# A change to a kernel

A Trainium2 kernel in raw Bass. Each change is traced through the code before it is run; then its result is given, and at the end why.

## The inputs

From the reference program:

~~~python
kernel_name = 'mk_pixart_resid_d2_seqx_r4_76b3ec'
~~~

The reference program's inputs, by name, type and shape:

~~~text
x: float32 [1, 2048, 256]
ctx_1024: float32 [1, 1601, 256]
condB_tau: float32 [1]
fside_BxS2_0: float32 [1, 1601]
condB_pt: float32 [1]
_lenS2: int32 [1]
L0_xcond_Wq: float32 [256, 256]
L0_xcond_bq: float32 [256]
L0_xcond_Wk: float32 [256, 256]
L0_xcond_bk: float32 [256]
L0_xcond_Wv: float32 [256, 256]
L0_xcond_bv: float32 [256]
L0_xcond_Wo: float32 [256, 256]
L0_xcond_bo: float32 [256]
L0_ffn_router_w: float32 [8, 256]
L0_ffn_router_b: float32 [8]
L0_ffn_expert_w: float32 [8, 256, 256]
L0_ffn_expert_b: float32 [8, 256]
L1_xcond_W_a: float32 [256, 256]
L1_xcond_W_c: float32 [256, 512]
L1_ffn_slot_init: float32 [64, 256]
L1_ffn_w1: float32 [512, 128]
L1_ffn_b1: float32 [128]
L1_ffn_w2: float32 [128, 64]
L1_ffn_b2: float32 [64]
L1_ffn_tau: float32 [1]
L1_ffn_Wih: float32 [768, 256]
L1_ffn_Whh: float32 [768, 256]
L1_ffn_bih: float32 [768]
L1_ffn_bhh: float32 [768]
L1_ffn_wq: float32 [256, 64]
L1_ffn_bq: float32 [64]
L1_ffn_wk: float32 [256, 64]
L1_ffn_bk: float32 [64]
L1_ffn_wv: float32 [256, 256]
L1_ffn_bv: float32 [256]
L1_ffn_ln_g: float32 [256]
L1_ffn_ln_b: float32 [256]
L1_ffn_wvp: float32 [256, 256]
L1_ffn_bvp: float32 [256]
L1_ffn_wo: float32 [256, 256]
L1_ffn_bo: float32 [256]
~~~

## The kernel

This version passes the check below. Parts that the changes do not touch are left out, as marked.

~~~python
from contextlib import ExitStack
import concourse.bass as bass
from concourse import mybir
F32 = mybir.dt.float32
BF16 = mybir.dt.bfloat16
I32 = mybir.dt.int32
ALU = mybir.AluOpType
ACT = mybir.ActivationFunctionType
AX = mybir.AxisListType
P = 128
T, D = 2048, 256
S = 1601
H, E = 16, 16
KT = D // P
CT = 512
NC = T // CT
TT = CT // P
HG = 4
NG = H // HG
ST = (S + P - 1) // P
LAST = S - (ST - 1) * P
NX = 8
NE = 2 * TT * NX // 4
W = 256
NS, TOPK = 64, 8
DQ, DH = 64, 128
QUARTERS = 4
SPLIT = (S + QUARTERS - 1) // QUARTERS
QUARTER_START = [min(q * SPLIT, S - SPLIT) for q in range(QUARTERS)]
UNITS = TT * HG * QUARTERS
SLOTS = NG * ST
LEAD = 14
SHIFT = 1
BIG = 1.0e9
PART_GROUPS = ((0, 0, 3), (3, 1, 2), (5, 2, 1))
DELTA_ROW = 96
MAX_ROW = 99
ROWS = 101
START = ([("L", 0), ("K", 0), ("T", 0), ("Q", 0), ("L", 1), ("K", 1)] + [("V", i) for i in range(4)] + [("K", 2)]
         + [("V", i) for i in range(4, 8)] + [("K", 3)] + [("V", i) for i in range(8, ST)]
         + [("T", 1), ("L", 2), ("Q", 1), ("M", 0), ("T", 2), ("L", 3), ("Q", 2), ("T", 3), ("W", 0), ("Q", 3)])
BLOCKS = [step for step in START if step[0] in "KQ"]
JOBS = (["y0", "y1", "t1a", "t1b", "router"] + [f"e{i}" for i in range(4)] + ["gateT"] + [f"e{i}" for i in range(4, 8)]
        + ["gb0", "gb1"] + [f"e{i}" for i in range(8, 16)]
        + ["t2a", "t2b", "score0", "score1", "aTa", "aTb", "z0", "z1", "t3a", "t3b", "h", "logits", "slots", "alphaT"])
JOB = {name: i for i, name in enumerate(JOBS)}
USES = len(JOBS) // 2
assert len(JOBS) % 2 == 0
def need(eng, sem, value):
    if not (isinstance(value, int) and value <= 0):
        eng.wait_ge(sem, value)
def units_of(k):
    per = NG * UNITS
    return [divmod(UNITS + LEAD + v, UNITS) for v in range(per * k // SLOTS, per * (k + 1) // SLOTS)]
def max_end(k):
    return next((j for j, u in units_of(k % SLOTS) if u == UNITS - 1), None)
def rows_of(st):
    return LAST if st == ST - 1 else P
def build(nc, io):
    with ExitStack() as ctx:
        def sb(name, shape, dt=F32):
            return ctx.enter_context(nc.sbuf_tensor(name, shape, dt))
        def ps(name, shape, dt=F32):
            return ctx.enter_context(nc.psum_tensor(name, shape, dt))
        def sem(name):
            return ctx.enter_context(nc.semaphore(name))
        q_parts = nc.dram_tensor("q_parts", (3, D, T + CT), BF16, kind="Internal").ap()
        k_parts = nc.dram_tensor("k_parts", (3, D, S), BF16, kind="Internal").ap()
        x3_dram = nc.dram_tensor("x3", (T, D), F32, kind="Internal").ap().rearrange("(a p) d -> p a d", p=P)
        x_dram = io["x"].rearrange("(a p) d -> p a d", p=P)
        xres = sb("xres", [P, TT, D])
        kst_raw = sb("k_stack", [P, H * S // 2 + 8])
        kst = kst_raw[:, 0:H * S // 2].bitcast(BF16).rearrange("p (h s) -> p h s", h=H)
        qst = sb("q_stack", [P, NG, HG, CT], BF16)
        v_sb = sb("v_heads", [P, ST, H, 32])
        probs_raw = sb("probs", [P, 2 * HG * CT])
        probs = probs_raw[:].rearrange("p (b h t) -> p b h t", b=2, h=HG)
# ... lines 78 to 98 left out
        rest = work2[:].rearrange("p t w -> p (t w)").rearrange("p (m n) -> p m n", m=2)
        ident = sb("ident", [P, P])
        z_pick = sb("z_pick", [P, HG])
        z_inv = sb("z_inv", [P, TT * HG])
# ... lines 103 to 136 left out
        mx = sb("mx", [P, QUARTERS, HG * TT])
        mxc = sb("mxc", [P, HG * TT])
        mrow = sb("mrow", [HG * TT, 2, P], BF16)
# ... lines 140 to 158 left out
        def late(n_rows, *shape):
            n = 1
            for x in shape:
                n *= x
            a = kst_raw[0:n_rows, at[0]:at[0] + n]
            at[0] += n
            assert at[0] <= H * S // 2
            if len(shape) == 2:
                a = a.rearrange("p (a b) -> p a b", a=shape[0])
            return a
# ... lines 169 to 184 left out
        ps_m = ps("ps_m", [P, 4, CT])
        ps_o = ps("ps_o", [P, CT])
        ps_x = ps("ps_x", [P, CT])
# ... lines 188 to 204 left out
        q_loaded = [sem(f"q_loaded{g}") for g in range(NG)]
# ... lines 206 to 209 left out
        def bank(job):
            return ps_m[:, 2 + JOB[job] % 2, :]
        def bank_free(eng, job, c):
            need(eng, bank_taken[JOB[job] % 2], USES * c + JOB[job] // 2)
        def filled(mm, job):
            mm.then_inc(bank_filled[JOB[job] % 2], 1)
        def wait_filled(eng, job, c):
            eng.wait_ge(bank_filled[JOB[job] % 2], USES * c + JOB[job] // 2 + 1)
        def taken(ins, job):
            ins.then_inc(bank_taken[JOB[job] % 2], 1)
        def wait_taken(eng, job, c):
            eng.wait_ge(bank_taken[JOB[job] % 2], USES * c + JOB[job] // 2 + 1)
# ... lines 222 to 250 left out
        N_CONST = 16 * len(const_loads)
        N_FILL = 16 * (len(wo_loads) + len(eb_loads))
        k_cols = [(i * CT, min(CT, S - i * CT)) for i in range((S + CT - 1) // CT)]
        N_BLOCKS = len(BLOCKS)
        def block_cols(kind, i):
            return k_cols[i][1] if kind == "K" else CT
        def wait_stored(eng, b, m):
            eng.wait_ge(parts_stored[b % 2][m], 16 * (b // 2 + 1))
        def load_q(eng, g, chunk):
            for j, part, n in PART_GROUPS:
                for i in range(n):
                    src = q_parts[part, HG * E * g:HG * E * (g + 1), bass.ds(chunk * CT, CT)]
                    eng.dma_start(qst[16 * (j + i):16 * (j + i) + 16, g, :, :], src.rearrange("(h e) t -> e h t", h=HG))\
                       .then_inc(q_loaded[g], 16)
        @block.sync
        def _(sp):
            def load_w(i, name):
                sp.dma_start(wqkv[:, i], io[name].rearrange("(k p) n -> p k n", p=P)).then_inc(w_loaded[i], 16)
            def load_ctx(i):
                at_col, n = k_cols[i]
                sp.dma_start(ctxT[:, :, at_col:at_col + n],
                             io["ctxT"].rearrange("(k p) s -> p k s", p=P)[:, :, at_col:at_col + n])\
                  .then_inc(ctx_loaded[i], 16)
# ... lines 274 to 280 left out
            load_ctx(2)
            load_ctx(3)
            for dst, src in const_loads:
                sp.dma_start(dst, src).then_inc(s["ld_const"], 16)
            sp.wait_ge(s["consts_set"], 1)
            for r in (MAX_ROW, MAX_ROW + 1):
                sp.dma_start(kst[r:r + 1, :, :], ones_sb[0:H, 0:S]).then_inc(s["ld_k"], 16)
            for g in range(NG):
                sp.dma_start(qst[DELTA_ROW:DELTA_ROW + 3, g, :, :], ones_sb[0:3, :]).then_inc(s["ld_ones"], 16)
            def store(b, kind, i):
                at_col, n = k_cols[i] if kind == "K" else (CT * i, CT)
                dst = k_parts if kind == "K" else q_parts
                for m in range(KT):
                    sp.wait_ge(s["blk_parts"], KT * b + m + 1)
                    sp.dma_start(dst[:, P * m:P * m + P, at_col:at_col + n].rearrange("a p n -> p a n"),
                                 part_bufs[b % 2][:, m, :, 0:n]).then_inc(parts_stored[b % 2][m], 16)
            def gather_k(b, i):
                at_col, n = k_cols[i]
                for m in range(KT):
                    wait_stored(sp, b, m)
                for j, _, copies in PART_GROUPS:
                    for a in range(copies):
                        sp.dma_start(kst[16 * (j + a):16 * (j + a) + 16, :, at_col:at_col + n],
                                     k_parts[a, :, at_col:at_col + n].rearrange("(h e) s -> e h s", h=H))\
                          .then_inc(s["ld_k"], 16)
            for b, (kind, i) in enumerate(BLOCKS):
                store(b, kind, i)
                if b and BLOCKS[b - 1][0] == "K":
                    gather_k(b - 1, BLOCKS[b - 1][1])
                if b == 4:
                    sp.wait_ge(s["delta_parts"], 1)
                    for a in range(3):
                        sp.dma_start(kst[DELTA_ROW + a:DELTA_ROW + a + 1, :, :], delta3[:, a, :]).then_inc(s["ld_delta_k"], 16)
                if b == 5:
                    sp.wait_ge(s["ld_delta_k"], 48)
                    for g in range(3):
                        load_q(sp, g, 0)
                    sp.dma_start(q_parts[:, :, T:T + CT], q_parts[:, :, 0:CT]).then_inc(s["q0_copied"], 16)
            sp.wait_ge(s["fills_set"], 1)
            for dst, src in wo_loads + eb_loads:
                sp.dma_start(dst, src).then_inc(s["ld_fill"], 16)
            for b in (N_BLOCKS - 2, N_BLOCKS - 1):
                for m in range(KT):
                    wait_stored(sp, b, m)
            sp.wait_ge(s["q0_copied"], 16)
            sp.wait_ge(s["blk_psum"], KT * N_BLOCKS)
            for k in range(KT):
                sp.dma_start(expert_w[:, k, :], io["expert_wT"][k]).then_inc(s["ld_expert"], 16)
            sp.wait_ge(s["mrow_ready"], 1)
            def load_m(g):
                for a in range(2):
                    sp.dma_start(qst[MAX_ROW + a:MAX_ROW + a + 1, g, :, :], mrow[:, a, :]).then_inc(m_loaded[g], 16)
            def store_x3(c):
                sp.wait_ge(s["x3_ready"], c + 1)
                sp.dma_start(x3_dram[:, bass.ds(c * TT, TT), :], xres[:]).then_inc(s["x3_stored"], 16)
            def chunk_loads(c, behind):
                for g in range(NG):
                    sp.wait_ge(s["mrow_ready"], NG * c + g + 2)
                    load_m((g + 1) % NG)
                    load_q(sp, (g + 3) % NG, c if g == 0 else c + 1)
                    if g == NG - 1:
                        if behind:
                            store_x3(c - 1)
                            sp.wait_ge(s["x3_stored"], 16 * c)
                        sp.dma_start(xres[:], x_dram[:, bass.ds(c * TT, TT), :]).then_inc(s["x_loaded"], 16)
            load_m(0)
            chunk_loads(0, False)
            with sp.Fori(1, NC) as c:
                chunk_loads(c, True)
            store_x3(NC - 1)
            for dst, src in slot_loads:
# ... lines 352 to 358 left out
            for g in range(NG):
                sp.wait_ge(q_loaded[g], 96 * (NC + (g < 3)))
            sp.wait_ge(m_loaded[0], 32 * (NC + 1))
            sp.wait_ge(s["out_stored"], 16 * NC)
        LN_SLOTS = (7, 28, 37)
        @block.gpsimd
        def _(pool):
# ... lines 366 to 372 left out
            def rsqrt(n):
                pool.wait_ge(s["var_ready"], n)
                pool.tensor_tensor(var_e[:], mv[:, :, 1], eps[:], ALU.add)
                pool.drain()
                pool.tensor_tensor(rstd[:], var_e[:], neg_half[:], ALU.pow).then_inc(s["rstd_ready"], 1)
# ... lines 378 to 380 left out
            pool.wait_ge(s["ld_delta"], 16)
            pool.tensor_scalar(delta_a, delta_a, E ** -0.5, None, ALU.mult)
            pool.drain()
            pool.tensor_copy(delta3[:, 0, :], delta_a)
# ... lines 385 to 393 left out
            pool.drain()
            pool.tensor_tensor(delta3[:, 2, :], delta_b, delta3[:, 1, :], ALU.subtract).then_inc(s["delta_parts"], 1)
            pool.memset(wo_pad[:], 0.0)
            pool.memset(eb[:], 0.0).then_inc(s["fills_set"], 1)
# ... lines 398 to 400 left out
            def repeat_z(c, g):
                pool.wait_ge(s["z_inverted"], NG * c + g + 1)
                z_wide = z_inv[:].unsqueeze(2).broadcast_to((P, TT * HG, 32))
                pool.tensor_tensor(z_sb[:].rearrange("p (a e) -> p a e", e=32), z_wide,
                                   one[:].unsqueeze(2).broadcast_to((P, TT * HG, 32)), ALU.mult)\
                    .then_inc(s["z_repeated"], 1)
            def behind(c, k):
                if k == 4:
                    pool.wait_ge(s["x_loaded"], 16 * (c + 1))
                    pool.tensor_tensor(xres[:], xres[:], bo0[:].unsqueeze(1).broadcast_to((P, TT, D)), ALU.add)\
                        .then_inc(s["xres_ready"], 1)
                if k in LN_SLOTS:
                    rsqrt(NC + 3 * c + LN_SLOTS.index(k) + 1)
            def chunk(c, first):
                for k in range(SLOTS):
                    g, st = k // ST, k % ST
                    if st == 3 and (g or not first):
                        repeat_z(c, g - 1)
                    if not first:
                        behind(c - 1, k - SHIFT)
# ... lines 421 to 431 left out
        def _(act):
# ... lines 433 to 438 left out
            for i, name in enumerate(("L0_bq", "L0_bk")):
                act.dma_start(qk_bias[:, i, :], io[name].rearrange("(k p) -> p k", p=P),
                              allow_slow_non_contiguous=True).then_inc(s["ld_cond"], 16)
            act.dma_start(delta_a, io["fside"].partition_broadcast(H)).then_inc(s["ld_delta"], 16)
            def block_hi(b, kind, i):
                n = block_cols(kind, i)
                bias, scale = (qk_bias[:, 1, :], 1.0) if kind == "K" else (qk_bias[:, 0, :], tau[:, 2:3])
                for m in range(KT):
                    act.wait_ge(s["blk_psum"], KT * b + m + 1)
                    if b:
                        act.wait_ge(s["blk_parts"], KT * (b - 1) + m + 1)
                    act.activation(q32[:, m, 0:n], ps_e[m][:, 0:n], ACT.Identity, bias=bias[:, m:m + 1], scale=scale)
                    if b >= 2:
                        wait_stored(act, b - 2, m)
                    act.activation(part_bufs[b % 2][:, m, 0, 0:n], ps_e[m][:, 0:n], ACT.Identity,
                                   bias=bias[:, m:m + 1], scale=scale).then_inc(s["blk_hi"], 1)
            act.wait_ge(s["masks_ready"], 1)
            for kind, i in START:
                if kind in "KQ":
                    block_hi(BLOCKS.index((kind, i)), kind, i)
                if kind == "T":
                    act.wait_ge(s["xnT_psum"], i + 1)
                    act.copy(xnT[:], ps_m[:, 2:4, :]).then_inc(s["xnT_ready"], 1)
                if kind == "T" and i + 2 < NC:
                    act.dma_start((xa, xb)[i % 2][:], x_dram[:, TT * (i + 2):TT * (i + 3), :]).then_inc(x_start[i % 2], 16)
# ... lines 464 to 470 left out
            def exps(c, k):
                n = rows_of(k % ST)
                need(act, s["pv_done"], SLOTS * c + k - 1)
                for h in range(HG):
                    act.wait_ge(s["qk_ready"], SLOTS * HG * c + HG * k + h + 1)
                    act.activation(probs[0:n, k % 2, h, :], ps_e[h % 2][0:n, :], ACT.Exp).then_inc(s["exp_done"], 1)
            def take_o(c, g):
                act.wait_ge(s["pv_done"], SLOTS * c + ST * (g + 1))
                need(act, s["att_ready"], NG * c + g)
                act.copy(o_raw[:], ps_o[:]).then_inc(s["o_taken"], 1)
            def take_xnT(names, c):
                for k, name in enumerate(names):
                    wait_filled(act, name, c)
                    taken(act.copy(xnT[:, k, :], bank(name)), name)
            def behind(c, k):
# ... lines 486 to 521 left out
                if k == 44:
                    wait_filled(act, "alphaT", c)
                    taken(act.copy(alphaT[0:NS, bass.ds(c * CT, CT)], bank("alphaT")[0:NS, :]), "alphaT")
            def chunk(c, first):
                for k in range(SLOTS):
                    g, st = k // ST, k % ST
                    if st == 1 and (g or not first):
                        take_o(c, g - 1)
                    exps(c, k)
                    if not first:
                        behind(c - 1, k - SHIFT)
            chunk(0, True)
            with act.Fori(1, NC) as c:
                chunk(c, False)
            take_o(NC, -1)
            for k in range(SLOTS):
                behind(NC - 1, k)
            act.wait_ge(s["p_rz"], 1)
            act.activation(rz, rz, ACT.Sigmoid).then_inc(s["p_sig"], 1)
            act.wait_ge(s["p_npre"], 1)
            act.activation(gate_n, gate_n, ACT.Tanh).then_inc(s["p_n"], 1)
            act.wait_ge(s["p_nmax"], 1)
            act.activation(att_s, ps_x[0:NS, 0:NS], ACT.Exp, bias=small[:, 2:3], scale=DQ ** -0.5,
                           accum_out=small[:, 3:4]).then_inc(s["p_exp"], 1)
        @block.tensor
        def _(pe):
            def project(b, kind, i):
                at_col, n = k_cols[i] if kind == "K" else (0, CT)
                src, w = (ctxT, 0) if kind == "K" else (xnT, 2)
                if i == 0:
                    pe.wait_ge(w_loaded[w], 16)
                if kind == "K":
                    pe.wait_ge(ctx_loaded[i], 16)
                else:
                    pe.wait_ge(s["xnT_ready"], i + 1)
                for m in range(KT):
                    if b:
                        pe.wait_ge(s["blk_hi"], KT * (b - 1) + m + 1)
                    for k in range(KT):
                        mm = pe.matmul(ps_e[m][:, 0:n], wqkv[:, w, k, P * m:P * m + P], src[:, k, at_col:at_col + n],
                                       start=(k == 0), stop=(k == KT - 1))
                    mm.then_inc(s["blk_psum"], 1)
            pe.wait_ge(s["ld_early"], 32)
            for kind, i in START:
                if kind in "KQ":
                    project(BLOCKS.index((kind, i)), kind, i)
                if kind == "T":
                    pe.wait_ge(s["xn_ready"], i + 1)
                    for k in range(KT):
                        for t in range(TT):
                            mm = pe.transpose(ps_m[:, 2 + k, P * t:P * t + P], xn[:, t, P * k:P * k + P], ident[:])
                    mm.then_inc(s["xnT_psum"], 1)
                if kind == "V":
                    n = rows_of(i)
                    if i == 0:
                        pe.wait_ge(w_loaded[1], 16)
                    if i >= 2:
                        pe.wait_ge(s["v_taken"], i - 1)
                    for k in range(KT):
                        mm = pe.matmul(ps_m[0:n, i % 2, 0:D], ctxT[:, k, P * i:P * i + n], wqkv[:, 1, k, :],
                                       start=(k == 0), stop=(k == KT - 1))
                    mm.then_inc(s["v_psum"], 1)
                if kind == "M":
                    pe.wait_ge(s["ld_const"], N_CONST)
                    pe.wait_ge(s["mean_ready"], 1)
                    for k in range(KT):
                        mm = pe.matmul(ps_x[:, 0:1], w1[:, KT + k, :], slot_mean[:, k:k + 1],
                                       start=(k == 0), stop=(k == KT - 1))
                    mm.then_inc(s["hb_psum"], 1)
                if kind == "W":
                    pe.wait_ge(s["ld_encwin"], 16)
                    pe.wait_ge(s["hb_ready"], 1)
                    for m in range(KT):
                        for k in range(KT):
                            pe.matmul(ps_x[:, W * m:W * m + W], wa[:, k, P * m:P * m + P], enc_win[:, k, :],
                                      start=(k == 0), stop=(k == KT - 1))
                    for m in range(KT):
                        for k in range(KT):
                            mm = pe.matmul(ps_o[:, D * m:D * m + D], enc_win[:, k, P * m:P * m + P], wc[:, k, :],
                                           start=(k == 0), stop=(k == KT - 1))
                    mm.then_inc(s["win_psum"], 1)
            pe.wait_ge(s["win_copied"], 1)
            pe.wait_ge(s["v_taken"], ST)
            pe.wait_ge(s["blk_hi"], KT * N_BLOCKS)
            def max_unit(u, c, j):
                g, n1 = j % NG, NG * c + j
                t, h, q = u // (QUARTERS * HG), (u // QUARTERS) % HG, u % QUARTERS
                if u == 0:
                    pe.wait_ge(q_loaded[j % NG], 96 * (c + j // NG + 1))
                need(pe, s["max_taken"], UNITS * n1 + u - 1)
                pe.matmul(ps_m[:, u % 2, 0:SPLIT], qst[0:MAX_ROW, g, h, P * t:P * t + P],
                          kst[0:MAX_ROW, HG * g + h, QUARTER_START[q]:QUARTER_START[q] + SPLIT],
                          start=True, stop=True).then_inc(s["max_ready"], 1)
            def max_rows(n1):
                need(pe, s["att_ready"], n1 - 1)
                pe.wait_ge(s["mx_ready"], n1 + 1)
                pe.transpose(ps_x[0:HG * TT, 0:P], mxc[:], ident[:]).then_inc(s["mT_ready"], 1)
            pe.wait_ge(s["ld_k"], 16 * (2 + 6 * len(k_cols)))
            pe.wait_ge(s["ld_delta_k"], 48)
            pe.wait_ge(s["ld_ones"], 16 * NG)
            for v in range(UNITS + LEAD):
                max_unit(v % UNITS, 0, v // UNITS)
            max_rows(0)
            pe.wait_ge(s["ld_fill"], N_FILL)
            pe.wait_ge(s["ld_expert"], 32)
            def pv(c, k, half):
                cols = slice(CT // 2 * half, CT // 2 * (half + 1))
                g, st = k // ST % NG, k % ST
                n = rows_of(st)
                if half == 0:
                    if st == 0:
                        need(pe, s["o_taken"], NG * c + g)
                    pe.wait_ge(s["exp_done"], HG * (SLOTS * c + k + 1))
                for h in range(HG):
                    mm = pe.matmul(ps_o[32 * h:32 * h + 32, cols], v_sb[0:n, st, HG * g + h, :],
                                   probs[0:n, k % 2, h, cols], start=(st == 0 and half == 0),
                                   stop=(st == ST - 1 and half == 1))
                if half == 1:
                    mm.then_inc(s["pv_done"], 1)
            def z_columns(c, g):
                pe.wait_ge(s["o_taken"], NG * c + g + 1)
                pe.wait_ge(s["mrow_ready"], NG * c + g + 2)
                for t in range(TT):
                    mm = pe.matmul(ps_x[:, HG * t:HG * t + HG], o_raw[:, P * t:P * t + P], z_pick[:],
                                   start=True, stop=True)
                mm.then_inc(s["z_cols"], 1)
            def spread_z(c, g):
                pe.wait_ge(s["z_repeated"], NG * c + g + 1)
                for t in range(TT):
                    mm = pe.matmul(ps_x[:, P * t:P * t + P], z_sb[:, P * t:P * t + P], ident[:], start=True, stop=True)
                mm.then_inc(s["z_ready"], 1)
            def to_xnT(names, n, c):
                pe.wait_ge(s["xn_ready"], n)
                for k, name in enumerate(names):
                    bank_free(pe, name, c)
                    for t in range(TT):
                        mm = pe.transpose(bank(name)[:, P * t:P * t + P], xn[:, t, P * k:P * k + P], ident[:])
                    filled(mm, name)
            def xnT_there(names, c):
                for name in names:
                    wait_taken(pe, name, c)
            def experts(i, c):
                name, t, j = f"e{i}", i // 4, i % 4
                bank_free(pe, name, c)
                for k in range(KT):
                    mm = pe.matmul(bank(name), xnT[:, k, P * t:P * t + P], expert_w[:, k, CT * j:CT * j + CT],
                                   start=(k == 0), stop=(k == KT - 1))
                filled(mm, name)
            def behind(c, k):
                if k in (5, 6):
                    name = f"y{k - 5}"
                    pe.wait_ge(s["att_ready"], NG * (c + 1))
                    bank_free(pe, name, c)
                    for t in range(2):
# ... lines 676 to 754 left out
                if k == 44:
# ... lines 756 to 764 left out
                    filled(mm, "alphaT")
            def chunk(c, first):
                for k in range(SLOTS):
                    g, st = k // ST, k % ST
# ... lines 769 to 772 left out
                    for h in range(HG):
# ... lines 774 to 779 left out
                        pe.matmul(ps_e[h % 2][0:n, :], kst[0:ROWS, HG * g + h, P * st:P * st + n],
                                  qst[0:ROWS, g, h, :], start=True, stop=True).then_inc(s["qk_ready"], 1)
                        for j, u in units[h:h + 1]:
                            max_unit(u, c, j)
# ... lines 784 to 804 left out
            def transpose_slots(src, ready, done):
                pe.wait_ge(s[ready], 1)
                for k in range(KT):
                    mm = pe.transpose(ps_x[:, NS * k:NS * k + NS], src[:, P * k:P * k + P], ident[0:NS, 0:NS])
                mm.then_inc(s[done], 1)
            def product(out, lhsT, rhs, first=True, last=True):
                for k in range(KT):
                    mm = pe.matmul(out, lhsT[:, k, :], rhs[:, k, :], start=(first and k == 0), stop=(last and k == KT - 1))
                return mm
            transpose_slots(vec, "p_si", "p_siT_ps")
            pe.wait_ge(s["ld_slot"], 16 * len(slot_loads))
            pe.wait_ge(s["p_siT"], 1)
            product(ps_m[0:NS, 0, :], sT, wihT[:, :, 0:2 * D], last=False)
            product(ps_m[0:NS, 0, :], slotT, whhT[:, :, 0:2 * D], first=False)
            product(ps_m[0:NS, 1, 0:D], sT, wihT[:, :, 2 * D:3 * D])
            product(ps_m[0:NS, 2, 0:D], slotT, whhT[:, :, 2 * D:3 * D]).then_inc(s["p_gi"], 1)
            transpose_slots(s_new, "p_snew", "p_snT_ps")
            pe.wait_ge(s["p_snT"], 1)
            product(ps_e[0][0:DQ, 0:NS], wqs, sT)
            product(ps_e[1][0:DQ, 0:NS], wks, sT)
            product(ps_m[0:NS, 3, 0:D], sT, wvs).then_inc(s["p_qkv"], 1)
            pe.wait_ge(s["p_qkT"], 1)
            pe.matmul(ps_x[0:NS, 0:NS], qkT[:, 0, :], qkT[:, 1, :], start=True, stop=True).then_inc(s["p_lg"], 1)
            pe.wait_ge(s["p_attn"], 1)
            pe.transpose(ps_x[0:NS, P:P + NS], att_s, ident[0:NS, 0:NS]).then_inc(s["p_attT_ps"], 1)
            pe.wait_ge(s["p_attT"], 1)
            pe.matmul(ps_m[0:NS, 0, 0:D], att_sT, comm, start=True, stop=True).then_inc(s["p_comm"], 1)
            transpose_slots(y_ln, "p_y", "p_yT_ps")
            pe.wait_ge(s["p_yT"], 1)
            product(ps_m[0:NS, 1, 0:D], sT, wvps).then_inc(s["p_sv"], 1)
            transpose_slots(vec, "p_svb", "p_svT_ps")
            pe.wait_ge(s["p_svT"], 1)
            product(ps_m[0:NS, 2, 0:D], sT, wos).then_inc(s["p_svo"], 1)
            pe.wait_ge(s["p_svo_sb"], 1)
            for c in range(NC):
                if c >= 2:
                    pe.wait_ge(s["out_ready"], c - 1)
                for t in range(TT):
                    mm = pe.matmul(ps_m[:, 2 * (c % 2) + t // 2, D * (t % 2):D * (t % 2) + D],
                                   alphaT[:, CT * c + P * t:CT * c + P * t + P], svo, start=True, stop=True)
                mm.then_inc(s["out_psum"], 1)
        @block.vector
        def _(dve):
            dve.wait_ge(s["ld_cond"], 96)
            scale = E ** -0.5
            dve.tensor_scalar(tau[:, 2:3], tau[:, 0:1], scale, None, ALU.mult)
            dve.tensor_scalar(win_f[:, 2:3], win_f[:, 0:1], -float(W // 2), 0.0, ALU.add, ALU.max)
            dve.tensor_copy(win_f[:, 4:5], win_i[:, 0:1])
            dve.tensor_scalar(rtau[:, 1:2], rtau[:, 0:1], -1.0, None, ALU.mult)
            dve.drain()
            dve.tensor_scalar(qk_bias[:, 0, :], qk_bias[:, 0, :], tau[:, 2:3], None, ALU.mult)
            dve.tensor_scalar(win_f[:, 3:4], win_f[:, 2:3], float(S - W), None, ALU.min)
            dve.tensor_scalar(win_f[:, 5:6], win_f[:, 0:1], -16.0, 0.0, ALU.add, ALU.max)
            dve.tensor_scalar(win_f[:, 6:7], win_f[:, 0:1], 16.0, win_f[:, 4:5], ALU.add, ALU.min)
            dve.tensor_tensor(rtau[:, 0:1], rtau[:, 0:1], rtau[:, 1:2], ALU.max)
            dve.drain()
            dve.tensor_copy(win_i[:, 1:2], win_f[:, 3:4]).then_inc(s["masks_ready"], 1)
            dve.tensor_scalar(rtau[:, 0:1], rtau[:, 0:1], 0.1, None, ALU.add)
            dve.drain()
            dve.tensor_copy(win_f[:, 7:8], win_i[:, 1:2]).then_inc(s["window_start"], 1)
            dve.reciprocal(rtau[:, 1:2], rtau[:, 0:1])
            dve.drain()
            def split(b, kind, i):
                n = block_cols(kind, i)
                parts = part_bufs[b % 2]
                for m in range(KT):
                    dve.wait_ge(s["blk_hi"], KT * b + m + 1)
                    dve.tensor_tensor(rest[:, m, 0:n], q32[:, m, 0:n], parts[:, m, 0, 0:n], ALU.subtract)
                    dve.drain()
                    dve.tensor_copy(parts[:, m, 1, 0:n], rest[:, m, 0:n])
                    dve.drain()
                    dve.tensor_tensor(parts[:, m, 2, 0:n], rest[:, m, 0:n], parts[:, m, 1, 0:n], ALU.subtract)\
                       .then_inc(s["blk_parts"], 1)
            def take_v(st):
                n = rows_of(st)
                dve.wait_ge(s["v_psum"], st + 1)
                dve.tensor_tensor(v_sb[0:n, st, :, 0:E], ps_m[0:n, st % 2, 0:D].rearrange("p (h e) -> p h e", h=H),
                                  bv0[0:n, :].rearrange("p (h e) -> p h e", h=H), ALU.add).then_inc(s["v_taken"], 1)
            def masks():
                dve.wait_ge(s["ld_const"], N_CONST)
                dve.tensor_scalar(iota_w[:], iota_w[:], win_f[:, 7:8], None, ALU.add)
                dve.tensor_reduce(slot_mean[:], slotT[:], AX.X, ALU.add)
                dve.drain()
                dve.tensor_scalar(slot_mean[:], slot_mean[:], 1.0 / NS, None, ALU.mult).then_inc(s["mean_ready"], 1)
                dve.tensor_scalar(keep[:], iota_w[:], win_f[:, 5:6], None, ALU.is_ge)
                dve.tensor_scalar(gauss[:], iota_w[:], win_f[:, 6:7], None, ALU.is_le)
                dve.tensor_scalar(iota_w[:], iota_w[:], win_f[:, 0:1], None, ALU.subtract)
                dve.drain()
                dve.tensor_tensor(keep[:], keep[:], gauss[:], ALU.mult)
                dve.drain()
                dve.tensor_scalar(neg_mask[:], keep[:], -1.0, BIG, ALU.add, ALU.mult)
                dve.tensor_tensor(iota_w[:], iota_w[:], iota_w[:], ALU.mult).then_inc(s["masks_ready"], 1)
            def stats(src):
                dve.drain()
                for t in range(TT):
                    dve.bn_stats(bst[:, t, :], src[:, t, :])
                dve.drain()
                for t in range(TT):
                    last = dve.bn_aggr(mv[:, t, :], bst[:, t, :])
                last.then_inc(s["var_ready"], 1)
            def normal(src, n):
                dve.wait_ge(s["rstd_ready"], n)
                for t in range(TT):
                    last = dve.tensor_scalar(xn[:, t, 0:D], src[:, t, :], mv[:, t, 0:1], rstd[:, t:t + 1],
                                             ALU.subtract, ALU.mult)
                last.then_inc(s["xn_ready"], 1)
            for kind, i in START:
                if kind in "KQ":
                    split(BLOCKS.index((kind, i)), kind, i)
                if kind == "L":
                    x_chunk = (xa, xb)[i % 2]
                    dve.wait_ge(x_start[i % 2], 16 * (i // 2 + 1))
                    stats(x_chunk)
                    if i:
                        dve.wait_ge(s["xnT_psum"], i)
                    normal(x_chunk, i + 1)
                if kind == "V":
                    if i == 0:
                        dve.wait_ge(s["v_ones_set"], 1)
                        dve.wait_ge(s["ld_early"], 32)
                    take_v(i)
                if kind == "M":
                    masks()
                    dve.wait_ge(s["hb_psum"], 1)
                    dve.tensor_tensor(hbias[:], ps_x[:, 0:1], b1[:], ALU.add).then_inc(s["hb_ready"], 1)
            def take_max(u, n1):
                t, h, q = u // (QUARTERS * HG), (u // QUARTERS) % HG, u % QUARTERS
                dve.wait_ge(s["max_ready"], UNITS * n1 + u + 1)
                col = TT * h + t
                dve.tensor_reduce(mx[:, q, col:col + 1], ps_m[:, u % 2, 0:SPLIT], AX.X, ALU.max)\
                   .then_inc(s["max_taken"], 1)
            def max_columns():
                dve.drain()
                dve.tensor_reduce(mxc[:], mx[:].rearrange("p q c -> p c q"), AX.X, ALU.max).then_inc(s["mx_ready"], 1)
                dve.drain()
            def max_out(n1):
                dve.wait_ge(s["mT_ready"], n1 + 1)
                dve.tensor_scalar(mrow[:, 0, :], ps_x[0:HG * TT, 0:P], -1.0, None, ALU.mult)
                dve.drain()
                dve.scalar_tensor_tensor(out=mrow[:, 1, :], in0=ps_x[0:HG * TT, 0:P], scalar=-1.0, in1=mrow[:, 0, :],
                                         op0=ALU.mult, op1=ALU.subtract).then_inc(s["mrow_ready"], 1)
            for v in range(UNITS + LEAD):
                take_max(v % UNITS, v // UNITS)
                if v == UNITS - 1:
                    max_columns()
            max_out(0)
            def invert_z(c, g):
                dve.wait_ge(s["z_cols"], NG * c + g + 1)
                dve.reciprocal(z_inv[:], ps_x[:, 0:TT * HG]).then_inc(s["z_inverted"], 1)
            def normalise(c, g):
                dve.wait_ge(s["z_ready"], NG * c + g + 1)
                dve.tensor_tensor(attc[:, g % NG, :], o_raw[:], ps_x[:], ALU.mult).then_inc(s["att_ready"], 1)
            def take_experts(i, c):
                t, j = i // 4, i % 4
                for e in (2 * j, 2 * j + 1):
                    dve.drain()
                    if e % 2 == 0:
                        wait_filled(dve, f"e{i}", c)
                    last = dve.scalar_tensor_tensor(out=xb[:, t, :], in0=bank(f"e{i}")[:, D * (e % 2):D * (e % 2) + D],
                                                    scalar=hot8[:, t, e:e + 1], in1=(xb if e else xa)[:, t, :],
                                                    op0=ALU.mult, op1=ALU.add)
                taken(last, f"e{i}")
            def behind(c, k):
                if k in (6, 7):
                    i = k - 6
                    dve.wait_ge(s["xres_ready"], c + 1)
                    wait_filled(dve, f"y{i}", c)
                    taken(dve.tensor_tensor(xa[:, 2 * i:2 * i + 2, :], xres[:, 2 * i:2 * i + 2, :],
                                            bank(f"y{i}").rearrange("p (a d) -> p a d", a=2), ALU.add), f"y{i}")
                if k == 7:
                    stats(xa)
                if k == 8:
                    normal(xa, NC + 3 * c + 1)
                if k == 11:
# ... lines 979 to 981 left out
                    dve.drain()
                    dve.tensor_reduce(st4[:, 2, :], lg8[:], AX.X, ALU.max)
                    dve.drain()
                    top = st4[:, 2, :].unsqueeze(2).broadcast_to((P, TT, NX))
                    dve.tensor_tensor(hot8[:], lg8[:], top, ALU.is_equal)
                    dve.drain()
                    dve.tensor_tensor(lg8[:], lg8[:], top, ALU.subtract).then_inc(s["lg8_ready"], 1)
                    dve.tensor_tensor(hot8[:], hot8[:], rank[:].unsqueeze(1).broadcast_to((P, TT, NX)), ALU.mult)
                    dve.drain()
                    dve.tensor_reduce(st4[:, 3, :], hot8[:], AX.X, ALU.max)
                    dve.drain()
                    dve.tensor_tensor(hot8[:], hot8[:], st4[:, 3, :].unsqueeze(2).broadcast_to((P, TT, NX)), ALU.is_equal)
                if k == 12:
                    dve.wait_ge(s["ex8_ready"], c + 1)
                    dve.tensor_reduce(st4[:, 4, :], ex8[:], AX.X, ALU.add)
                    dve.drain()
                    dve.reciprocal(st4[:, 5, :], st4[:, 4, :])
# ... lines 999 to 1046 left out
                if k == 42:
# ... lines 1048 to 1055 left out
                    dve.drain()
                    dve.tensor_scalar(st4[:, 1, :], top8[:, :, 0], -1.0, None, ALU.mult).then_inc(s["lg_ready"], 1)
                    for t in range(TT):
                        dve.match_replace(lgr[:, t, :], top8[:, t, :], lg[:, t, :], -3.0e38)
# ... lines 1060 to 1072 left out
                if k == 45:
                    wait_filled(dve, "slots", c)
                    taken(dve.tensor_tensor(slot_acc[:], slot_acc[:], bank("slots")[0:NS, 0:D + 1], ALU.add), "slots")
                    dve.drain()
            def chunk(c, first):
                for k in range(SLOTS):
                    g, st = k // ST, k % ST
# ... lines 1080 to 1102 left out
            dve.memset(alphaT_raw[NS:NS + 1, :], 1.0)
            dve.wait_ge(s["ld_slot"], 16 * len(slot_loads))
            dve.tensor_scalar(small[:, 0:1], slot_acc[:, D:D + 1], 1e-8, None, ALU.add)
            dve.drain()
            dve.reciprocal(small[:, 1:2], small[:, 0:1])
            dve.drain()
            dve.tensor_scalar(vec, slot_acc[:, 0:D], small[:, 1:2], None, ALU.mult).then_inc(s["p_si"], 1)
            dve.tensor_tensor(b_ih[:, 0:2 * D], b_ih[:, 0:2 * D], b_hh[:, 0:2 * D], ALU.add)
            def copy_T(ready, done):
                dve.wait_ge(s[ready], 1)
                dve.tensor_copy(sT, ps_x[:, 0:KT * NS].rearrange("p (k n) -> p k n", k=KT)).then_inc(s[done], 1)
            copy_T("p_siT_ps", "p_siT")
            dve.wait_ge(s["p_gi"], 1)
            dve.tensor_tensor(rz, ps_m[0:NS, 0, :], b_ih[:, 0:2 * D], ALU.add).then_inc(s["p_rz"], 1)
            dve.tensor_tensor(gate_n, ps_m[0:NS, 1, 0:D], b_ih[:, 2 * D:3 * D], ALU.add)
            dve.tensor_tensor(hid_n, ps_m[0:NS, 2, 0:D], b_hh[:, 2 * D:3 * D], ALU.add)
# ... lines 1119 to 1131 left out
            for i in range(2):
                dve.tensor_scalar(qkT[:, i, :], ps_e[i][0:DQ, 0:NS], b_qk[:, i:i + 1], None, ALU.add)
            dve.tensor_tensor(comm, ps_m[0:NS, 3, 0:D], b_v, ALU.add).then_inc(s["p_qkT"], 1)
            dve.wait_ge(s["p_lg"], 1)
            dve.tensor_reduce(small[:, 4:5], ps_x[0:NS, 0:NS], AX.X, ALU.max)
            dve.drain()
            dve.tensor_scalar(small[:, 2:3], small[:, 4:5], -(DQ ** -0.5), None, ALU.mult).then_inc(s["p_nmax"], 1)
            dve.wait_ge(s["p_exp"], 1)
            dve.reciprocal(small[:, 5:6], small[:, 3:4])
            dve.drain()
            dve.tensor_scalar(att_s, att_s, small[:, 5:6], None, ALU.mult).then_inc(s["p_attn"], 1)
            dve.wait_ge(s["p_attT_ps"], 1)
            dve.tensor_copy(att_sT, ps_x[0:NS, P:P + NS]).then_inc(s["p_attT"], 1)
            dve.wait_ge(s["p_comm"], 1)
            dve.tensor_tensor(y_ln, s_new, ps_m[0:NS, 0, 0:D], ALU.add)
# ... lines 1147 to 1157 left out
            dve.wait_ge(s["p_sv"], 1)
            dve.tensor_tensor(vec, ps_m[0:NS, 1, 0:D], b_vp, ALU.add).then_inc(s["p_svb"], 1)
            copy_T("p_svT_ps", "p_svT")
            dve.wait_ge(s["p_svo"], 1)
            dve.tensor_copy(svo[0:NS, :], ps_m[0:NS, 2, 0:D]).then_inc(s["p_svo_sb"], 1)
            dve.wait_ge(s["x_end_loaded"], 16)
            for c in range(NC):
                dve.wait_ge(s["out_psum"], c + 1)
                tok = x_end[:, TT * c:TT * c + TT, :].rearrange("p (b a) d -> p b (a d)", b=2)
                dve.tensor_tensor(tok, tok, ps_m[:, 2 * (c % 2):2 * (c % 2) + 2, :], ALU.add).then_inc(s["out_ready"], 1)
def kernel(**inputs):
    import numpy as np
# ... lines 1170 to 1197 left out
    io = {k: nc.dram_tensor(f"in_{k}", a.shape, _mybir.dt.from_np(a.dtype), kind="ExternalInput").ap() for k, a in arrays.items()}
    io["out"] = nc.dram_tensor("out_0", (T, D), _mybir.dt.float32, kind="ExternalOutput").ap()
# ... lines 1200 to 1203 left out
~~~

## The check

Each version is built for the chip and then run in the instruction-level simulator with its race detector on. The run must end, and the outputs must be finite and agree with the reference within bounds. A version can fail by a data race, a semaphore race, a deadlock, NaN or inf, wrong values, a read of memory that it has not written, or a refusal by the build. The simulator fills memory that was never written with NaN and refuses most reads of bytes that still belong to an earlier tile.

## Change 1, to the kernel above

~~~diff
--- before.py
+++ after.py
@@ -36,9 +36,16 @@
 DELTA_ROW = 96
 MAX_ROW = 99
 ROWS = 101
-START = ([("L", 0), ("K", 0), ("T", 0), ("Q", 0), ("L", 1), ("K", 1)] + [("V", i) for i in range(4)] + [("K", 2)]
-         + [("V", i) for i in range(4, 8)] + [("K", 3)] + [("V", i) for i in range(8, ST)]
-         + [("T", 1), ("L", 2), ("Q", 1), ("M", 0), ("T", 2), ("L", 3), ("Q", 2), ("T", 3), ("W", 0), ("Q", 3)])
+U_SIZE = 6
+def run_of(kind, first, end):
+    return [(kind, i) for i in range(first, end)]
+START = ([("L", 0), ("K", 0), ("T", 0), ("Q", 0)] + run_of("V", 0, 2) + [("K", 1)] + run_of("V", 2, 5) + [("K", 2)]
+         + run_of("V", 5, 8) + [("K", 3), ("L", 1)] + run_of("V", 8, ST) + [("T", 1)] + run_of("U", 0, 1)
+         + [("L", 2), ("Q", 1)] + run_of("U", 1, 3) + [("M", 0), ("T", 2)] + run_of("U", 3, 4) + [("L", 3), ("Q", 2)]
+         + run_of("U", 4, 6) + [("T", 3), ("W", 0)] + run_of("U", 6, 8) + [("Q", 3)]
+         + run_of("U", 8, (UNITS + LEAD) // U_SIZE))
+assert (UNITS + LEAD) % U_SIZE == 0
+LAST_K = ("K", ST // 4)
 BLOCKS = [step for step in START if step[0] in "KQ"]
 JOBS = (["y0", "y1", "t1a", "t1b", "router"] + [f"e{i}" for i in range(4)] + ["gateT"] + [f"e{i}" for i in range(4, 8)]
         + ["gb0", "gb1"] + [f"e{i}" for i in range(8, 16)]
@@ -305,13 +312,13 @@
                           .then_inc(s["ld_k"], 16)
             for b, (kind, i) in enumerate(BLOCKS):
                 store(b, kind, i)
-                if b and BLOCKS[b - 1][0] == "K":
+                if b and BLOCKS[b - 1][0] == "K" and BLOCKS[b - 1] != LAST_K:
                     gather_k(b - 1, BLOCKS[b - 1][1])
-                if b == 4:
+                if BLOCKS[b] == LAST_K:
                     sp.wait_ge(s["delta_parts"], 1)
                     for a in range(3):
                         sp.dma_start(kst[DELTA_ROW + a:DELTA_ROW + a + 1, :, :], delta3[:, a, :]).then_inc(s["ld_delta_k"], 16)
-                if b == 5:
+                    gather_k(b, i)
                     sp.wait_ge(s["ld_delta_k"], 48)
                     for g in range(3):
                         load_q(sp, g, 0)
@@ -561,8 +568,29 @@
                         mm = pe.matmul(ps_e[m][:, 0:n], wqkv[:, w, k, P * m:P * m + P], src[:, k, at_col:at_col + n],
                                        start=(k == 0), stop=(k == KT - 1))
                     mm.then_inc(s["blk_psum"], 1)
+            def max_unit(u, c, j):
+                g, n1 = j % NG, NG * c + j
+                t, h, q = u // (QUARTERS * HG), (u // QUARTERS) % HG, u % QUARTERS
+                if u == 0:
+                    pe.wait_ge(q_loaded[j % NG], 96 * (c + j // NG + 1))
+                need(pe, s["max_taken"], UNITS * n1 + u - 1)
+                pe.matmul(ps_m[:, u % 2, 0:SPLIT], qst[0:MAX_ROW, g, h, P * t:P * t + P],
+                          kst[0:MAX_ROW, HG * g + h, QUARTER_START[q]:QUARTER_START[q] + SPLIT],
+                          start=True, stop=True).then_inc(s["max_ready"], 1)
+            def max_rows(n1):
+                need(pe, s["att_ready"], n1 - 1)
+                pe.wait_ge(s["mx_ready"], n1 + 1)
+                pe.transpose(ps_x[0:HG * TT, 0:P], mxc[:], ident[:]).then_inc(s["mT_ready"], 1)
             pe.wait_ge(s["ld_early"], 32)
             for kind, i in START:
+                if (kind, i) == ("U", 0):
+                    pe.wait_ge(s["ld_k"], 16 * (2 + 6 * len(k_cols)))
+                    pe.wait_ge(s["ld_delta_k"], 48)
+                    pe.wait_ge(s["ld_ones"], 16 * NG)
+                    pe.wait_ge(s["v_taken"], ST)
+                if kind == "U":
+                    for v in range(U_SIZE * i, U_SIZE * (i + 1)):
+                        max_unit(v % UNITS, 0, v // UNITS)
                 if kind in "KQ":
                     project(BLOCKS.index((kind, i)), kind, i)
                 if kind == "T":
@@ -600,28 +628,9 @@
                             mm = pe.matmul(ps_o[:, D * m:D * m + D], enc_win[:, k, P * m:P * m + P], wc[:, k, :],
                                            start=(k == 0), stop=(k == KT - 1))
                     mm.then_inc(s["win_psum"], 1)
+            max_rows(0)
             pe.wait_ge(s["win_copied"], 1)
-            pe.wait_ge(s["v_taken"], ST)
             pe.wait_ge(s["blk_hi"], KT * N_BLOCKS)
-            def max_unit(u, c, j):
-                g, n1 = j % NG, NG * c + j
-                t, h, q = u // (QUARTERS * HG), (u // QUARTERS) % HG, u % QUARTERS
-                if u == 0:
-                    pe.wait_ge(q_loaded[j % NG], 96 * (c + j // NG + 1))
-                need(pe, s["max_taken"], UNITS * n1 + u - 1)
-                pe.matmul(ps_m[:, u % 2, 0:SPLIT], qst[0:MAX_ROW, g, h, P * t:P * t + P],
-                          kst[0:MAX_ROW, HG * g + h, QUARTER_START[q]:QUARTER_START[q] + SPLIT],
-                          start=True, stop=True).then_inc(s["max_ready"], 1)
-            def max_rows(n1):
-                need(pe, s["att_ready"], n1 - 1)
-                pe.wait_ge(s["mx_ready"], n1 + 1)
-                pe.transpose(ps_x[0:HG * TT, 0:P], mxc[:], ident[:]).then_inc(s["mT_ready"], 1)
-            pe.wait_ge(s["ld_k"], 16 * (2 + 6 * len(k_cols)))
-            pe.wait_ge(s["ld_delta_k"], 48)
-            pe.wait_ge(s["ld_ones"], 16 * NG)
-            for v in range(UNITS + LEAD):
-                max_unit(v % UNITS, 0, v // UNITS)
-            max_rows(0)
             pe.wait_ge(s["ld_fill"], N_FILL)
             pe.wait_ge(s["ld_expert"], 32)
             def pv(c, k, half):
@@ -908,7 +917,28 @@
                     last = dve.tensor_scalar(xn[:, t, 0:D], src[:, t, :], mv[:, t, 0:1], rstd[:, t:t + 1],
                                              ALU.subtract, ALU.mult)
                 last.then_inc(s["xn_ready"], 1)
+            def take_max(u, n1):
+                t, h, q = u // (QUARTERS * HG), (u // QUARTERS) % HG, u % QUARTERS
+                dve.wait_ge(s["max_ready"], UNITS * n1 + u + 1)
+                col = TT * h + t
+                dve.tensor_reduce(mx[:, q, col:col + 1], ps_m[:, u % 2, 0:SPLIT], AX.X, ALU.max)\
+                   .then_inc(s["max_taken"], 1)
+            def max_columns():
+                dve.drain()
+                dve.tensor_reduce(mxc[:], mx[:].rearrange("p q c -> p c q"), AX.X, ALU.max).then_inc(s["mx_ready"], 1)
+                dve.drain()
+            def max_out(n1):
+                dve.wait_ge(s["mT_ready"], n1 + 1)
+                dve.tensor_scalar(mrow[:, 0, :], ps_x[0:HG * TT, 0:P], -1.0, None, ALU.mult)
+                dve.drain()
+                dve.scalar_tensor_tensor(out=mrow[:, 1, :], in0=ps_x[0:HG * TT, 0:P], scalar=-1.0, in1=mrow[:, 0, :],
+                                         op0=ALU.mult, op1=ALU.subtract).then_inc(s["mrow_ready"], 1)
             for kind, i in START:
+                if kind == "U":
+                    for v in range(U_SIZE * i, U_SIZE * (i + 1)):
+                        take_max(v % UNITS, v // UNITS)
+                        if v == UNITS - 1:
+                            max_columns()
                 if kind in "KQ":
                     split(BLOCKS.index((kind, i)), kind, i)
                 if kind == "L":
@@ -927,26 +957,6 @@
                     masks()
                     dve.wait_ge(s["hb_psum"], 1)
                     dve.tensor_tensor(hbias[:], ps_x[:, 0:1], b1[:], ALU.add).then_inc(s["hb_ready"], 1)
-            def take_max(u, n1):
-                t, h, q = u // (QUARTERS * HG), (u // QUARTERS) % HG, u % QUARTERS
-                dve.wait_ge(s["max_ready"], UNITS * n1 + u + 1)
-                col = TT * h + t
-                dve.tensor_reduce(mx[:, q, col:col + 1], ps_m[:, u % 2, 0:SPLIT], AX.X, ALU.max)\
-                   .then_inc(s["max_taken"], 1)
-            def max_columns():
-                dve.drain()
-                dve.tensor_reduce(mxc[:], mx[:].rearrange("p q c -> p c q"), AX.X, ALU.max).then_inc(s["mx_ready"], 1)
-                dve.drain()
-            def max_out(n1):
-                dve.wait_ge(s["mT_ready"], n1 + 1)
-                dve.tensor_scalar(mrow[:, 0, :], ps_x[0:HG * TT, 0:P], -1.0, None, ALU.mult)
-                dve.drain()
-                dve.scalar_tensor_tensor(out=mrow[:, 1, :], in0=ps_x[0:HG * TT, 0:P], scalar=-1.0, in1=mrow[:, 0, :],
-                                         op0=ALU.mult, op1=ALU.subtract).then_inc(s["mrow_ready"], 1)
-            for v in range(UNITS + LEAD):
-                take_max(v % UNITS, v // UNITS)
-                if v == UNITS - 1:
-                    max_columns()
             max_out(0)
             def invert_z(c, g):
                 dve.wait_ge(s["z_cols"], NG * c + g + 1)
~~~

### Trace

1. The diff, hunk by hunk.
 - START: `U_SIZE = 6`, `run_of`, new order; V0..V12 spread among K blocks; L1 after K3; U0..U12 among the Q blocks; `LAST_K`.
 - SP: the gather of the last K block, the delta rows and `load_q` move into the pass of `LAST_K` (`kst`, `qst`, `ld_k`, `ld_delta_k`, `q_loaded`).
 - PE START loop: `max_unit` per U step (`ps_m` banks 0 and 1, `max_ready`, `max_taken`), with the former waits at U0.
 - PE after START: `max_rows(0)` now precedes `win_copied` and `blk_hi`; the old unit loop is gone.
 - DVE START loop: `take_max` and `max_columns` per U step (`mx`, `mxc`); the old loop is gone.

2. Counts. T=2048, CT=512, so NC=4, TT=4. UNITS = 4·4·4 = 64, and 64+14 = 78 = 13·6. The runs are U0; 1-2; 3; 4-5; 6-7; 8-12: all 78 units, in order. ST = 13, so `LAST_K` = ("K", 3). BLOCKS is K0,Q0,K1,K2,K3,Q1,Q2,Q3, the old order, so parities, `blk_psum`, `blk_hi` and `blk_parts` counts are unchanged. UNITS, LEAD and ST are defined above START.

3. SP by hand.
 - b=1, `gather_k(0)`; b=2, the previous block is Q0, nothing; b=3, `gather_k(2)`; b=4, `gather_k(3)` since K2 is not `LAST_K`. Then come delta, `gather_k(4, 3)`, `load_q` and the copy of `q_parts`. At b=5 the previous block is `LAST_K`, so no second gather. `ld_k` reaches 16·(2+24), as waited.
 - Does `load_q` of chunk 0 read `q_parts` before Q0's store has landed? Q0 is b=1, on `parts_stored[1][m]`. `gather_k(3)` waits for 16·(3//2+1) = 32 there. Only blocks 1 and 3 have been issued on that semaphore by then, so 32 is both in full.
 - `gather_k(4)` waits `parts_stored[0][m]` at 48: blocks 0, 2, 4, again everything issued. The Trainium skill's warning about two DMAs sharing a semaphore concerns a partial count filled by a later DMA; no later one is in flight.
 - Q1's later store writes columns 512 on, disjoint from 0:512 and T:T+CT.

4. Can SP stall the others? It now waits for K3's store, for `delta_parts` and for `ld_delta_k` before store(5). ACT's `block_hi` for b=5 needs `wait_stored` of b=3, and b=6 needs b=4; both stores have been issued. K3's split needs only b=2's store. So `delta_parts` may even depend on L1, which follows K3 on DVE, without a cycle.

5. V order against its data. V0,V1 follow K0 (ctx columns 0..511). V2..V4 follow K1; V4 is columns 512..639, loaded with K1. V5..V7 end at 1023, K1. V8..V11 end at 1535, loaded with K2; V12 is column 1536 on, loaded with K3, waited by project K3. Banks alternate i%2 with `v_taken` at i-1: V2 waits for 1, V12 for 11.

6. V0 on DVE waits for `v_ones_set`, and V0 now precedes L1. Would Pool set it only after `rsqrt(2)`? That would be a cycle. Pool's lines 366-372, 378-380 and 398-400 are left out, so this stays unseen; no printed line puts `v_ones_set` behind `rsqrt(2)`.

7. T and L steps. DVE's L1 waits for `xnT_psum` 1, from T0, which PE ran long before. T1 waits `xn_ready` 2; ACT copies; Q1 waits `xnT_ready` 2, and T2 follows Q1 on PE, so banks 2 and 3 are not overwritten before the copy. L2 needs `xnT_psum` 2 (T1, before U0 on PE); L3 needs 3 (T2, before U3). ACT's loads into `xa`/`xb` still follow the `xnT_psum` of the matching chunk.

8. U steps by hand.
 - U0 on PE waits `ld_k`, `ld_delta_k`, `ld_ones` and `v_taken` 13, then `q_loaded[0]` 96. Bank 0 was last V12's and bank 1 V11's; 13 taken covers both.
 - u=0 and u=1 need max_taken -1 and 0, which `need` skips. u=2 needs 1: bank 0 has been reduced. u=63 needs 62. v=64 is u=0, j=1: n1=1, need 63, and `q_loaded[1]` 96, loaded by the `range(3)` loop. v=77 is u=13: need 76.
 - The matmul is 401 fp32 columns, under one bank. Rows 0:99 need 96 gathered rows plus three delta rows in `kst` and three ones rows in `qst`, all under the waits. Rows 99 and 100 are not read, so `load_m(0)` does not collide.
 - ACT copies only banks 2 and 3 and reads `ps_e` meanwhile, so different banks.

9. Is there a PE/DVE cycle in the interleaving? PE: U0, Q1, U1, U2, M, T2, U3, Q2, U4, U5, T3, W, U6, U7, Q3, U8... DVE: U0, L2, split Q1, U1, U2, M, U3, L3, split Q2, U4..U7, split Q3, U8... PE runs at most two units ahead and each partner step has the same relative order. M: `masks` gives `mean_ready` before waiting `hb_psum`. T3 needs `xn_ready` 4 from L3, which needs T2 only. No cycle.

10. `mx` and `mxc`. After v=63, in U10, `max_columns` drains, reduces 64 columns into `mxc`, drains; v=64 then overwrites `mx`. Each `mx[:, q, col]` was written in units 0..63. `max_out(0)` stays after the loop.

11. `max_rows(0)` writes `ps_x[0:16, 0:128]`, where W left `ps_x[:, 0:512]`. Its `win_copied` wait now comes later. Is W's reader finished?
 - The transpose waits `mx_ready` 1. That comes from DVE at U10, which follows `split` of Q3, b=7. That split waits `blk_hi` 16, raised by ACT's `block_hi(7)`.
 - W's copy must be on ACT or DVE, since GpSimd and DMA cannot reach PSUM, by the Trainium skill. DVE's START loop is printed in full and has no W, so it lies in ACT's left-out lines 464-470. In the START loop, W precedes Q3, so the copy precedes the `blk_hi` increment on ACT's strict FIFO queue.
 - Chain: ACT copy, `blk_hi`, split, `mx_ready`, transpose. It holds if the copy sits in that loop; were it behind the loop, nothing would order it. The lines are unseen, but their place right after the T branch fits a loop branch.
 - `need(att_ready, -1)` is skipped, and M's read of `ps_x` is closed by `hb_ready` before W.

12. Waits of the removed block: `win_copied` still precedes `pv` into `ps_o`; `v_taken` moved to U0; `blk_hi` still precedes scores into `ps_e`. Expert weights still load only after `blk_psum` 16 and so after every V, which precede Q3 on PE.

13. Weighing: nothing printed fails. The riskiest new access is the transpose into `ps_x` ahead of `win_copied`, closed through `dve.wait_ge(s["blk_hi"], KT * b + m + 1)` for b=7. Remaining doubts are the unseen ACT W branch and Pool's order. The forecast is a pass.

Verdict before the run: it passes the check (chance of passing: 83 in 100).

### Result

The version passed the check.

## Why change 1 passed

A near version deadlocked:

~~~text
DeadlockException: Deadlock detected!
simulate(): machine quiescent with 12 timeline(s) still parked — deadlock:
  Core 0: DVE waits for PE, PE waits for SP, SP waits for DVE.
  The program has branches, so an instruction said to be still to come may never run.
  Core 0: DVE is stuck at I-7251 (TensorReduce, kernel.py:923): max_ready (Sem136) is 0 and must be >= 1. PE I-2316 (Matmult, kernel.py:576) would add 1, but comes 2 instructions after I-2314, where PE is stuck; 589 more instructions would add to it.
[cut]
~~~

From that version to this one:

~~~diff
--- before.py
+++ after.py
@@ -46,4 +46,5 @@
          + run_of("U", 8, (UNITS + LEAD) // U_SIZE))
 assert (UNITS + LEAD) % U_SIZE == 0
+LAST_K = ("K", ST // 4)
 BLOCKS = [step for step in START if step[0] in "KQ"]
 JOBS = (["y0", "y1", "t1a", "t1b", "router"] + [f"e{i}" for i in range(4)] + ["gateT"] + [f"e{i}" for i in range(4, 8)]
@@ -312,11 +313,11 @@
             for b, (kind, i) in enumerate(BLOCKS):
                 store(b, kind, i)
-                if b and BLOCKS[b - 1][0] == "K":
+                if b and BLOCKS[b - 1][0] == "K" and BLOCKS[b - 1] != LAST_K:
                     gather_k(b - 1, BLOCKS[b - 1][1])
-                if b == 4:
+                if BLOCKS[b] == LAST_K:
                     sp.wait_ge(s["delta_parts"], 1)
                     for a in range(3):
                         sp.dma_start(kst[DELTA_ROW + a:DELTA_ROW + a + 1, :, :], delta3[:, a, :]).then_inc(s["ld_delta_k"], 16)
-                if b == 5:
+                    gather_k(b, i)
                     sp.wait_ge(s["ld_delta_k"], 48)
                     for g in range(3):
~~~

It holds because every DMA that U0 waits for on PE is issued by SP before SP waits for Q1; U0's wait for `v_taken` 13 is met by DVE ahead of its own U0. `BLOCKS` is K0, Q0, K1, K2, K3, Q1, Q2, Q3, so b=4 is K3 and b=5 is Q1. In the pass `if BLOCKS[b] == LAST_K:`, the line `gather_k(b, i)` brings `ld_k` to 16·(2+24) = 416, and `load_q` follows. Only then does `store(5)` wait for `blk_parts` 11.

The near version gathered K3 at b=5, after `store(b, kind, i)`, and kept `load_q` in `if b == 5:`. The ring follows: SP in `store(5)` needs Q1's split. DVE must finish U0 before that split and sits at `max_ready` 0. PE's U0 needs the gather behind SP's wait. The message prints this ring: "DVE waits for PE, PE waits for SP, SP waits for DVE". Its printed part does not name PE's semaphore; by the code it is `ld_k`, the first wait of U0, which stays below 416 without the K3 gather.

In the kernel before the change the same late gather was harmless: the units followed the whole START loop, so Q1's split never stood behind a unit.

The deciding rule comes from the code: each engine runs its own instruction stream in order, so a wait must not stand ahead of the instruction that, through other engines, would meet it.

On a chip. No chip run of this version is shown, and a pass in the simulator leaves that open.

The trace in hindsight. The forecast was right. Steps 3 and 4 put the K3 gather and `load_q` "before store(5)", and step 8 listed U0's waits. The ring PE, SP, DVE was never joined: step 9 tested only PE against DVE.

False in step 1: "the delta rows and `load_q` move"; the delta rows were already at `b == 4`, which is K3. Only the K3 gather and the former `b == 5` body moved: the wait on `ld_delta_k`, `load_q` and the copy of `q_parts`.

False in step 9: L3 "needs T2 only"; it also waits for `x_start[1]` at 32 and `rstd_ready` at 4.

Steps 6 and 11 rested on left-out Pool and ACT lines, step 11 on a guess about where the copy stands. The pass settles for the simulator that `v_ones_set` makes no cycle and that the early `max_rows(0)` raised no race there.

To carry over. When work that waits on DMA results moves earlier in PE's and DVE's streams, check that the queue issuing those DMAs does not first wait for a result which those engines produce only after the moved work.
